# A change to a kernel

A Trainium2 kernel in raw Bass. Each change is traced through the code before it is run; then its result is given, and at the end why.

## The inputs

From the reference program:

~~~python
kernel_name = 'mk_macaron_d2_jaxref_r8_512e28'
~~~

The reference program's inputs, by name, type and shape:

~~~text
L0_attn_x: float32 [2, 512, 256]
L0_attn_Wq: float32 [256, 256]
L0_attn_bq: float32 [256]
L0_attn_Wk: float32 [64, 256]
L0_attn_bk: float32 [64]
L0_attn_Wv: float32 [64, 256]
L0_attn_bv: float32 [64]
L0_attn_Wo: float32 [256, 256]
L0_attn_bo: float32 [256]
L0_ffn_classifier_w: float32 [12, 256]
L0_ffn_e_score_correction_bias: float32 [12]
L0_ffn_gate_w: float32 [8, 128, 256]
L0_ffn_up_w: float32 [8, 128, 256]
L0_ffn_down_w: float32 [8, 256, 128]
L1_attn_W_qkvz: float32 [256, 12288]
L1_attn_W_ba: float32 [256, 64]
L1_attn_conv_weight: float32 [8192, 1, 4]
L1_attn_A_log: float32 [32]
L1_attn_dt_bias: float32 [32]
L1_attn_norm_weight: float32 [128]
L1_attn_W_out: float32 [4096, 256]
L1_ffn_gate_w: float32 [256, 8]
L1_ffn_gate_b: float32 [8]
L1_ffn_fc1_w: float32 [8, 256, 1024]
L1_ffn_fc1_b: float32 [8, 1024]
L1_ffn_fc2_w: float32 [8, 1024, 256]
L1_ffn_fc2_b: float32 [8, 256]
L1_ffn_alpha: float32 [8]
~~~

## The kernel

This version passes the check below. Parts that the changes do not touch are left out, as marked.

~~~python
from contextlib import ExitStack, contextmanager
import numpy as np
import concourse.bass as bass
from concourse import mybir
ALU = mybir.AluOpType
ACT = mybir.ActivationFunctionType
F32 = mybir.dt.float32
U32 = mybir.dt.uint32
BF16 = mybir.dt.bfloat16
AX_X = mybir.AxisListType.X
P = 128
BANK = 512
B, T, D = 2, 512, 256
NTOK = B * T
NT = NTOK // P
KD = D // P
# ... lines 17 to 20 left out
SLOT = 32
# ... lines 22 to 26 left out
C = 64
# ... lines 28 to 31 left out
NBC = NCH * B
BASE = 16
# ... lines 34 to 51 left out
class Model:
    def __init__(self, nc, ctx):
        self.nc = nc
        sb = lambda name, shape: ctx.enter_context(nc.sbuf_tensor(name, shape, F32))
        self.x = sb("x_res", [P, NT, D])
        self.xn = sb("xn", [P, NT, D])
        self.xnT = sb("xnT", [P, KD, NTOK])
# ... lines 59 to 64 left out
class LayerNorm:
    def __init__(self, nc, sem, m):
        self.nc, self.m = nc, m
        self.chain = sem("ln_chain")
# ... lines 69 to 73 left out
    def vector(self, dve):
# ... lines 75 to 85 left out
        for t in range(NT):
            nc.vector.tensor_scalar(m.xn[:, t, :], m.x[:, t, :], m.mv[:, t, 0:1], m.rstd[:, t:t + 1],
                                    ALU.subtract, ALU.mult).then_inc(self.xn_ready, 1)
    def tensor(self, pe, banks):
        m = self.m
        for t in range(NT):
# ... lines 92 to 94 left out
            for k in range(KD):
                last = pe.transpose(banks[t % 2][:, k * P:(k + 1) * P], m.xn[:, t, k * P:(k + 1) * P], m.ident[:])
# ... lines 97 to 133 left out
def moe_zero(nc, m, tag, clsT, bias, gateT, upT, downT, iota_in):
    with ExitStack() as ctx:
        sb = lambda name, shape, dt=F32: ctx.enter_context(nc.sbuf_tensor(f"{tag}_{name}", shape, dt))
        sem = ctx.enter_context(semaphores(nc, tag))
        ps = ctx.enter_context(nc.psum_tensor(f"{tag}_ps", [P, 8, BANK], F32))
# ... lines 139 to 147 left out
        ix = sb("ix", [P, NT, 8], U32)
# ... lines 149 to 153 left out
        down_w = [sb(f"down{s}", [P, D]) for s in range(2)]
# ... lines 155 to 166 left out
        chain_sem = sem("chain")
        H_FREE, Y_FREE, A_FREE = 2, 8, 2
        gate_b, up_b, y_b, r_b = [ps[:, i] for i in (0, 1)], [ps[:, i] for i in (2, 3)], [ps[:, i] for i in (4, 5)], ps[:, 6]
# ... lines 170 to 172 left out
        def _(sp):
# ... lines 174 to 176 left out
            with sp.Fori(0, STEPS) as i:
                for s in range(2):
                    sp.wait_ge(y_ready, i * 8 + (4 * s - 4 + Y_FREE))
                    e = 2 * i + s
                    sp.dma_start(gate_w[s][:], gateT[bass.ds(e, 1)].rearrange("a (k p) i -> p (a k) i", p=P)).then_inc(w_loaded[s], 16)
                    sp.dma_start(up_w[s][:], upT[bass.ds(e, 1)].rearrange("a (k p) i -> p (a k) i", p=P)).then_inc(w_loaded[s], 16)
                    sp.dma_start(down_w[s][:], downT[bass.ds(e, 1)].rearrange("a p d -> p (a d)")).then_inc(w_loaded[s], 16)
        @block.scalar
        def _(act):
            ln.scalar(act, y_b)
# ... lines 187 to 194 left out
        def _(pe):
            pe.sem_inc(y_ready, Y_FREE)
            ln.tensor(pe, y_b)
# ... lines 198 to 213 left out
            def down(i, u):
                pe.wait_ge(h_ready, i * UNITS + (u + 1 + H_FREE))
                for p in range(2):
                    pe.wait_ge(acc_done, i * 2 * UNITS + (2 * u + p - 1 + A_FREE))
                    for q in range(2):
                        last = pe.matmul(y_b[p][:, q * D:(q + 1) * D], h[u % 2][:, (2 * p + q) * P:(2 * p + q + 1) * P],
# ... lines 220 to 228 left out
        def _(dve):
# ... lines 230 to 238 left out
            nc.vector.tensor_tensor(logit[:], lg, wide(red), ALU.subtract).then_inc(shifted, 1)
# ... lines 240 to 248 left out
            for t in range(NT):
                nc.vector.scalar_tensor_tensor(out=m.x[:, t, :], in0=m.xn[:, t, :], scalar=zero_w[:, t:t + 1],
# ... lines 251 to 256 left out
            def accumulate(i, u):
                half = u % 2
                dve.wait_ge(acc_done, i * 2 * UNITS + (2 * u + A_FREE))
                for p in range(2):
                    dve.wait_ge(y_ready, i * 2 * UNITS + (2 * u + p + 1 + Y_FREE))
                    for q in range(2):
                        t = half * HT + 2 * p + q
                        last = nc.vector.scalar_tensor_tensor(
                            out=m.x[:, t, :], in0=y_b[p][:, q * D:(q + 1) * D],
                            scalar=w[:, bass.ds(2 * i + u // 2, 1), t], in1=m.x[:, t, :], op0=ALU.mult, op1=ALU.add)
                    last.then_inc(acc_done, 1)
            with dve.Fori(0, STEPS) as i:
                hidden(i, 0)
                for u in range(1, UNITS):
                    hidden(i, u)
# ... lines 272 to 285 stand in the diff
    ones = np.ones((P, P), np.float32)
    group, expert = r // E1, r % E1
    same = expert[:, None] == expert[None, :]
    groups = (same & (group[:, None] < group[None, :])).astype(np.float32)
    count = (expert[:, None] == np.arange(E1)[None, :]).astype(np.float32)
    e = np.arange(E1)
# ... lines 292 to 300 stand in the diff
        sem = ctx.enter_context(semaphores(nc, tag))
        ps = ctx.enter_context(nc.psum_tensor(f"{tag}_ps", [P, 8, BANK], F32))
        ln = LayerNorm(nc, sem, m)
        gw = sb("gw", [P, KD, E1])
        gbias = sb("gbias", [P, E1])
        alpha_b = sb("alpha_b", [P, E1])
        iota = sb("iota", [P, E1])
        b2 = sb("b2", [E1, D])
        route = sb("route", [P, R_WIDTH])
# ... lines 310 to 313 left out
        ix = sb("ix", [P, NT, 8], U32)
        ixf = sb("ixf", [P, NT, 2])
        hot = sb("hot", [P, 2, NT, E1])
        either = sb("either", [P, NT, E1])
        totals = sb("totals", [P, P])
        over = sb("over", [P, E1, E1 - 1])
        extra = sb("extra", [P, E1])
# ... lines 321 to 333 stand in the diff
        owner = sb("owner", [P, TILES - E1], mybir.dt.int32)
        wt = sb("wt", [P, NT, E1])
        w = sb("w", [P, 2 * NT])
        w1 = sb("w1", [P, E1, KD, F1])
        w2 = sb("w2", [P, E1, NF, D])
        b1 = sb("b1", [P, E1, NF])
        b1_now = [sb(f"b1_now{s}", [P, NF]) for s in range(2)]
        w1_now = sb("w1_now", [P, 2, KD, F1 // 2])
        xs = sb("xs", [P, RING, D])
        ys = sb("ys", [P, 3, D])
        xT = [sb(f"xT{s}", [P, KD, P]) for s in range(2)]
        wT = sb("wT", [E1, NTOK])
        hT = [m.xnT[:, s, :].rearrange("p (f n) -> p f n", f=NF) for s in range(2)]
        gathered = [m.xn, m.xnT[:].rearrange("p k n -> p (k n)").rearrange("p (t d) -> p t d", t=NT)]
# ... lines 348 to 356 left out
        place_ready = sem("place_ready")
# ... lines 358 to 360 left out
        token_ready = sem("token_ready")
        tokens_found = sem("tokens_found")
        tokens_ready = sem("tokens_ready")
        xs_loaded = [sem(f"xs_loaded{n}") for n in range(RING)]
# ... lines 365 to 368 left out
        b2_ready = sem("b2_ready")
        b2_added = sem("b2_added")
# ... lines 371 to 376 left out
        y_copied = sem("y_copied")
        ys_stored = [sem(f"ys_stored{n}") for n in range(3)]
        ys_back = [sem(f"ys_back{t}") for t in range(NT)]
        chain_sem = sem("chain")
        h_b, y_b, r_b, t_b = [ps[:, i] for i in range(4)], [ps[:, i] for i in (4, 5)], ps[:, 6], ps[:, 7]
# ... lines 382 to 384 left out
        tile_rows = lambda rows, n: rows[n * P:(n + 1) * P, :]
        @block.sync
        def _(sp):
# ... lines 388 to 391 left out
            sp.dma_start(route[:], route_in).then_inc(small_loaded, 16)
            sp.dma_start(b2[:], fc2_b).then_inc(small_loaded, 16)
            sp.dma_start(b1[:], fc1_b.rearrange("e p f -> p e f")).then_inc(small_loaded, 16)
            for e in range(E1):
                if e == 1:
                    sp.wait_ge(ln.xn_ready, NT)
# ... lines 398 to 425 stand in the diff
            act.wait_ge(shifted, 1)
            nc.scalar.activation(expd[:], logit[:], ACT.Exp).then_inc(exp_ready, 1)
            act.wait_ge(small_loaded, SMALL)
            act.wait_ge(owner_ready, 1)
            for i in range(TILES):
                bias = b1[:, i, :] if i < E1 else b1_now[i % 2][:]
                if i >= E1:
                    e = nc.scalar.value_load(owner[0:1, i - E1:i - E1 + 1], min_val=0, max_val=E1 - 1)
                    nc.scalar.activation(b1_now[i % 2][:], b1[:, bass.ds(e, 1), :].rearrange("p a f -> p (a f)"),
# ... lines 435 to 438 left out
                for half in range(2):
                    act.wait_ge(fc1_ready, 2 * i + half + 1)
                    for q in range(HT):
                        f = half * HT + q
                        last = nc.scalar.activation(hT[i % 2][:, f, :], h_b[2 * (i % 2) + half][:, q * P:(q + 1) * P], ACT.Gelu,
# ... lines 444 to 449 left out
        def _(pe):
            ln.tensor(pe, y_b)
# ... lines 452 to 456 left out
            last.then_inc(logits_ready, 1)
            pe.wait_ge(hot_ready, 2)
            picks = hot[:].rearrange("p r t e -> p (r t e)")
            pe.matmul(y_b[0][:, 0:P], picks, route[:, R_ONES:R_ONES + P], start=True, stop=True).then_inc(totals_ready, 1)
            pe.matmul(y_b[1][:, 0:P], route[:, R_BEFORE:R_BEFORE + P], picks, start=True, stop=False)
# ... lines 462 to 472 stand in the diff
            expert = {}
            def turn(i):
                pe.wait_ge(xs_loaded[i % RING], 16 * (i // RING + 1))
                if i >= 2:
                    pe.wait_ge(xT_copied, i - 1)
                for k in range(KD):
                    last = pe.transpose(x_b[i % 2][:, k * P:(k + 1) * P], xs[:, i % RING, k * P:(k + 1) * P], m.ident[:])
                last.then_inc(turned, 1)
            def first(i):
# ... lines 482 to 488 left out
                for half in range(2):
# ... lines 490 to 493 left out
                    for q in range(HT):
                        f = half * HT + q
                        for k in range(KD):
                            last = pe.matmul(h_b[2 * (i % 2) + half][:, q * P:(q + 1) * P], of(k, f), xT[i % 2][:, k, :],
                                             start=(k == 0), stop=(k == KD - 1))
                    last.then_inc(fc1_ready, 1)
            def second(i):
                of = (lambda f: w2[:, i, f, :]) if i < E1 else (
                    lambda f: w2[:, bass.ds(expert[i], 1), f, :].rearrange("p a d -> p (a d)"))
                pe.wait_ge(h_ready, 2 * (i + 1))
                if i >= 2:
                    pe.wait_ge(y_copied, i - 1)
                for f in range(NF):
                    last = pe.matmul(y_b[i % 2][:, 0:D], hT[i % 2][:, f, :], of(f), start=(f == 0), stop=(f == NF - 1))
# ... lines 508 to 510 left out
            for i in range(TILES):
                first(i)
                if i + 2 < TILES:
# ... lines 514 to 516 left out
            second(TILES - 1)
            pe.wait_ge(weights_ready, 1)
            pe.wait_ge(xT_copied, TILES)
# ... lines 520 to 523 left out
            for g in range(4):
                pe.wait_ge(wT_copied, g // 2 + 1)
                pe.wait_ge(h_ready, 2 * TILES)
                for q in range(2):
                    t = 2 * g + q
                    last = pe.matmul(h_b[g][:, q * D:(q + 1) * D], wT[:, t * P:(t + 1) * P], b2[:], start=True, stop=True)
                last.then_inc(b2_ready, 1)
        @block.vector
        def _(dve):
# ... lines 533 to 552 left out
            nc.vector.tensor_tensor(logit[:], logit[:], m8[:, :, 0:1].broadcast_to([P, NT, E1]), ALU.subtract).then_inc(shifted, 1)
            dve.wait_ge(totals_ready, 1)
            nc.vector.tensor_copy(totals[:], y_b[0][:, 0:P]).then_inc(totals_copied, 1)
# ... lines 556 to 558 left out
            rank = y_b[1][:, 0:P].rearrange("p (j e) -> p j e", j=2 * NT)
            number = y_b[1][:, P:P + E1]
            every = lambda a: a[:, None, :].broadcast_to([P, 2 * NT, E1])
            picked = hot[:].rearrange("p r t e -> p (r t) e")
            chain(nc.vector.tensor_tensor(over[:], number[:, :, None].broadcast_to([P, E1, E1 - 1]),
                                          route[:, None, R_STEPS:R_STEPS + E1 - 1].broadcast_to([P, E1, E1 - 1]), ALU.is_gt))
            chain(nc.vector.tensor_reduce(extra[:], over[:], AX_X, ALU.add))
            chain(nc.vector.tensor_tensor(lower[:], route[:, R_LOWER:R_LOWER + E1 * E1].rearrange("p (a b) -> p a b", a=E1),
# ... lines 567 to 570 left out
            chain(nc.vector.tensor_reduce(rank_f[:], held[:], AX_X, ALU.add))
            chain(nc.vector.tensor_tensor(above[:], each(rank_f), route[:, None, R_STEPS:R_STEPS + E1 - 1].broadcast_to([P, 2 * NT, E1 - 1]),
                                          ALU.is_ge))
            chain(nc.vector.tensor_reduce(tier[:], above[:], AX_X, ALU.add))
            chain(nc.vector.scalar_tensor_tensor(out=slot[:], in0=tier[:], scalar=-float(P), in1=rank_f[:], op0=ALU.mult, op1=ALU.add))
            chain(nc.vector.tensor_tensor(held[:], picked, every(first_extra), ALU.mult))
            chain(nc.vector.tensor_reduce(held_first[:], held[:], AX_X, ALU.add))
            by_pick = lambda a: a[:].rearrange("p (r t) -> p r t", r=2)
            chosen = ixf[:].rearrange("p t r -> p r t")
            chain(nc.vector.scalar_tensor_tensor(out=held_first[:], in0=held_first[:], scalar=float(E1 - 1), in1=tier[:], op0=ALU.add, op1=ALU.add))
            chain(nc.vector.tensor_tensor(by_pick(held_first), by_pick(held_first), chosen, ALU.subtract))
            chain(nc.vector.scalar_tensor_tensor(out=held_first[:], in0=tier[:], scalar=0.0, in1=held_first[:], op0=ALU.is_gt, op1=ALU.mult))
            chain(nc.vector.tensor_tensor(by_pick(tile_f), by_pick(held_first), chosen, ALU.add))
            over_tiles = lambda a: a[:, :, None].broadcast_to([P, 2 * NT, TILES])
            chain(nc.vector.tensor_tensor(in_tile[:], over_tiles(tile_f),
# ... lines 586 to 600 stand in the diff
            nc.vector.tensor_copy(owner[:], owner_f[:]).then_inc(owner_ready, 1)
            dve.wait_ge(exp_ready, 1)
            chain(nc.vector.tensor_tensor(expd[:], expd[:], either[:], ALU.mult))
            chain(nc.vector.tensor_reduce(red[:], expd[:], AX_X, ALU.add))
            chain(nc.vector.reciprocal(red[:], red[:]))
            chain(nc.vector.scalar_tensor_tensor(out=expd[:], in0=expd[:], scalar=0.5, in1=wide(red), op0=ALU.mult, op1=ALU.mult))
            nc.vector.tensor_tensor(wt[:], expd[:], row(alpha_b), ALU.mult).then_inc(weights_ready, 1)
            dve.wait_ge(weights_ready, 1)
            for r in range(2):
                chain(nc.vector.tensor_tensor(held[:, r * NT:(r + 1) * NT, :], hot[:, r], wt[:], ALU.mult))
            chain(nc.vector.tensor_reduce(w[:], held[:], AX_X, ALU.add))
            def copy_x(i):
# ... lines 613 to 615 left out
                nc.vector.tensor_copy(xT[i % 2][:].rearrange("p k n -> p (k n)"), x_b[i % 2][:, 0:D]).then_inc(xT_copied, 1)
            def copy_w1(i):
# ... lines 618 to 622 left out
                for half in range(2):
                    if i > E1:
                        dve.wait_ge(fc1_ready, 2 * (i - 1) + half + 1)
                    nc.vector.tensor_copy(w1_now[:, half], w1[:, bass.ds(e, 1), :, half * F1 // 2:(half + 1) * F1 // 2]
                                          .rearrange("p a k f -> p (a k) f")).then_inc(w1_copied, 1)
            def copy_y(i):
                dve.wait_ge(y_ready, i + 1)
                if i >= 3:
                    dve.wait_ge(ys_stored[i % 3], 16 * (i // 3))
                nc.vector.tensor_copy(ys[:, i % 3, :], y_b[i % 2][:, 0:D]).then_inc(y_copied, 1)
            copy_x(0)
            copy_x(1)
            for i in range(TILES):
                if i + 2 < TILES:
                    copy_x(i + 2)
                if i >= 1:
                    copy_y(i - 1)
# ... lines 640 to 650 stand in the diff
                    j = r * NT + t
                    chain(nc.vector.scalar_tensor_tensor(out=m.x[:, t, :], in0=gathered[r][:, t, :], scalar=w[:, j:j + 1],
                                                         in1=m.x[:, t, :], op0=ALU.mult, op1=ALU.add))
_CONSTS = {}
def host_constants():
    eye = np.eye(P, dtype=np.float32)
    iota = np.broadcast_to(np.arange(16, dtype=np.float32), (P, 16))
    r = np.arange(P)
    causal = np.where(r[:, None] >= r[None, :], 0.0, -2.0 ** 100).astype(np.float32)
    inv = (np.float32(10000.0) ** (-2.0 * np.arange(HD // 2, dtype=np.float32) / HD)).astype(np.float32)
    theta = np.arange(T, dtype=np.float32)[:, None] * inv[None, :]
    both = (np.cos(theta) + np.sin(theta)).astype(np.float32)
    both = np.concatenate([both, both], axis=1).T
    slot = np.zeros((SLOT, T), np.float32)
    slot[:HD] = both
    slot[HD] = 1.0
    rope = np.tile(slot, (HKV, 1))
# ... lines 668 to 671 left out
    tri = up.astype(np.float32)
    ones = np.ones((P, P), np.float32)
    last = (same & (t[:, None] == C - 1)).astype(np.float32)
    last0 = np.zeros((P, P), np.float32)
    last0[C - 1] = 1.0
    last1 = np.zeros((P, P), np.float32)
    last1[P - 1] = 1.0
    cap = np.where(up, CLIP, -1e4).astype(np.float32)
    masks = []
    for size in (2 * BASE, 4 * BASE):
# ... lines 682 to 684 left out
        masks.append((off | (eye > 0)).astype(np.float32))
    table = np.concatenate([eye, causal, tri, ones, last, last0, last1], axis=1)
    stacked = lambda full: np.concatenate([full[0:C, 0:C], full[C:P, C:P]], axis=0)
    eye16 = np.tile(np.eye(BASE, dtype=np.float32).reshape(1, BASE * BASE), (P, 1))
    compact = np.concatenate([stacked(a) for a in [eye, cap, tri - eye] + masks], axis=1)
    return {"c_table": np.ascontiguousarray(table), "c_iota": np.ascontiguousarray(iota), "c_rope": np.ascontiguousarray(rope),
            "c_compact": np.ascontiguousarray(compact), "c_eye16": eye16, "c_route": route_constants()}
# ... lines 692 to 705 left out
def attention(nc, m, tag, WqT, bq, WkT, bk, WvT, bv, WoT, bo, table, rope_in):
    with ExitStack() as ctx:
        sb = lambda name, shape, dt=F32: ctx.enter_context(nc.sbuf_tensor(f"{tag}_{name}", shape, dt))
        ps = ctx.enter_context(nc.psum_tensor(f"{tag}_ps", [P, 8, BANK], F32))
        qT = sb("qT", [P, REP, NTOK])
        kT = sb("kT", [P, NTOK])
        v = sb("v", [P, NT, HKV, SLOT])
        wo = sb("wo", [P, KD, D])
        bo_b = sb("bo_b", [P, D])
        mask = sb("mask", [P, P], BF16)
        ident = sb("ident", [P, P], BF16)
        with ExitStack() as ctx2:
# ... lines 718 to 720 left out
            wq_in = sb2("wq_in", [P, KD, D])
# ... lines 722 to 754 left out
            def _(pool):
# ... lines 756 to 769 left out
                nc.gpsimd.tensor_scalar(rope_q[:], rope[:], float(HD) ** -0.5, None, ALU.mult).then_inc(padded, 1)
# ... lines 771 to 813 left out
        with ExitStack() as ctx2:
# ... lines 815 to 820 left out
            zeroed, s_ready, max_ready, turned, q_ready, sT_ready, e_ready, p_ready, pv_ready, y_copied, y_turned, rden_ready, y_done = (
                sem(n) for n in ("zeroed", "s_ready", "max_ready", "turned", "q_ready", "sT_ready", "e_ready", "p_ready", "pv_ready",
                                 "y_copied", "y_turned", "rden_ready", "y_done"))
            block = ctx2.enter_context(nc.Block())
            y_b, aux = ps[:, 6], ps[:, 7]
# ... lines 826 to 828 left out
            slot = lambda place: ps[:, 2 * (place % 3):2 * (place % 3) + 2]
# ... lines 830 to 838 left out
            def _(pe):
# ... lines 840 to 842 left out
                def rows_of_scores(n):
                    pair, b, r, gp, t = item(n)
                    slot_free(rows_place(n))
                    for i in range(2):
                        rows = slice((2 * gp + i) * SLOT, (2 * gp + i + 1) * SLOT)
                        pe.matmul(slot(rows_place(n))[:, i, 0:(t + 1) * P], qT[rows, r, b * T + t * P:b * T + (t + 1) * P],
                                  kT[rows, b * T:b * T + (t + 1) * P], start=True, stop=False)
                    for i in range(2):
                        mm = pe.matmul(slot(rows_place(n))[:, i, t * P:(t + 1) * P], ident[:], mask[:], start=False, stop=True)
                    mm.then_inc(s_ready, 1)
                def keys_of_scores(n):
# ... lines 854 to 857 left out
                    for i in range(2):
                        rows = slice((2 * gp + i) * SLOT, (2 * gp + i + 1) * SLOT)
                        mm = pe.matmul(slot(keys_place(n))[:, i, 0:T - j * P], kT[rows, b * T + j * P:b * T + (j + 1) * P],
                                       qT[rows, r, b * T + j * P:(b + 1) * T], start=True, stop=True)
                    mm.then_inc(sT_ready, 1)
                def values(n):
                    pair, b, r, gp, j = item(n)
                    pe.wait_ge(p_ready, n + 1)
                    if n % (2 * HT) == 0 and pair:
                        pe.wait_ge(y_copied, pair)
                    for i in range(2):
                        g = 2 * gp + i
                        mm = pe.matmul(y_b[g * SLOT:(g + 1) * SLOT, j * P:T], v[:, b * HT + j, g, :], pT[n % PT_BUFS][:, i, 0:T - j * P],
# ... lines 871 to 881 left out
                def turn_y(pair):
                    pe.wait_ge(y_copied, pair + 1)
# ... lines 884 to 906 left out
            def _(act):
                def copy_y(pair):
# ... lines 909 to 911 left out
                    nc.scalar.activation(y_sb[pair % 2][:], y_b, ACT.Copy).then_inc(y_copied, 1)
                for n in range(ITEMS):
# ... lines 914 to 917 left out
                    nc.scalar.activation(pT[n % PT_BUFS][:, :, 0:T - j * P], slot(keys_place(n))[:, :, 0:T - j * P],
# ... lines 919 to 932 left out
            def _(dve):
                def maximum(n):
                    pair, b, r, gp, t = item(n)
                    dve.wait_ge(s_ready, n + 1)
                    nc.vector.tensor_reduce(neg_max[pair % 2][:, t, 2 * gp:2 * gp + 2, HD], slot(rows_place(n))[:, :, 0:(t + 1) * P],
# ... lines 938 to 943 left out
                def normalise(pair):
# ... lines 945 to 948 left out
                    y = m.xn[:, b * HT:(b + 1) * HT, :].rearrange("p t (g r d) -> p t g r d", g=HKV, r=REP)[:, :, :, r, :]
# ... lines 950 to 964 left out
        with ExitStack() as ctx2:
# ... lines 966 to 970 left out
            def _(pe):
                def turn(t):
                    if t >= 2:
                        pe.wait_ge(t_copied, t - 1)
                    for k in range(KD):
                        mm = pe.transpose(ps[:, 2 + t % 2, k * P:(k + 1) * P], m.xn[:, t, k * P:(k + 1) * P], m.ident[:])
                    mm.then_inc(t_ready, 1)
                turn(0)
                for t in range(NT):
# ... lines 980 to 984 left out
                    for k in range(KD):
                        mm = pe.matmul(ps[:, t % 2, 0:D], m.xnT[:, k, t * P:(t + 1) * P], wo[:, k, :], start=(k == 0), stop=(k == KD - 1))
# ... lines 987 to 995 left out
            def _(dve):
                nc.vector.tensor_tensor(m.x[:], m.x[:], bo_b[:, None, :].broadcast_to([P, NT, D]), ALU.add).then_inc(biased, 1)
                dve.wait_ge(biased, 1)
                for t in range(NT):
                    dve.wait_ge(o_ready, t + 1)
                    nc.vector.tensor_tensor(m.x[:, t, :], m.x[:, t, :], ps[:, t % 2, 0:D], ALU.add).then_inc(added, 1)
KINDS = 8
(K_BETA, K_NBETA, K_CUM, K_NGE, K_GE, K_KD, K_GL) = range(7)
def delta_gates(nc, m, tag, W_ba, A_log, dt_bias, table, cf, cum_rows):
    with ExitStack() as ctx:
        sb = lambda name, shape, dt=F32: ctx.enter_context(nc.sbuf_tensor(f"{tag}_{name}", shape, dt))
        sem = ctx.enter_context(semaphores(nc, tag))
        ps = ctx.enter_context(nc.psum_tensor(f"{tag}_ps", [P, 8, BANK], F32))
        ln = LayerNorm(nc, sem, m)
        wba = sb("wba", [P, KD, HK * 2 * GRP])
        tri, last, last0, last1 = (sb(n, [P, P]) for n in ("tri", "last", "last0", "last1"))
# ... lines 1012 to 1022 left out
        def _(sp):
# ... lines 1024 to 1031 left out
            for part in range(2):
                heads = slice(part * HK // 2, (part + 1) * HK // 2)
                for h in range(GRP):
                    sp.dma_start(cum_rows[h, heads].rearrange("k n t -> (k n) t"), by_row[:, part, h * C:(h + 1) * C]).then_inc(stored, 16)
            sp.wait_ge(stored, 16 * 2 * GRP)
        @block.tensor
        def _(pe):
# ... lines 1039 to 1055 left out
            for part in range(2):
                mm = pe.transpose(ps[:, 6, part * P:(part + 1) * P], cum_t[:, part * P:(part + 1) * P], m.ident[:])
# ... lines 1058 to 1074 left out
        def _(dve):
# ... lines 1076 to 1079 left out
            for h in range(GRP):
                for j in range(2):
                    src = ps[h * C:(h + 1) * C, j, :].rearrange("p (n k v) -> p k n v", k=HK, v=2 * GRP)
                    rows, cols = slice(h * C, (h + 1) * C), slice(8 * j, 8 * j + 8)
                    chain(nc.vector.tensor_copy(braw[rows, :, cols], src[:, :, :, h]))
                    chain(nc.vector.tensor_tensor(z[rows, :, cols], src[:, :, :, GRP + h],
                                                  dt[rows, :, None].broadcast_to([C, HK, 8]), ALU.add))
# ... lines 1087 to 1202 left out
def delta_net(nc, m, tag, W_qkvz, W_ba, conv_w, A_log, dt_bias, norm_w, W_out, table, compact, eye16_in):
    with ExitStack() as ctx:
# ... lines 1205 to 1209 left out
        sb = lambda name, shape, dt=F32: ctx.enter_context(nc.sbuf_tensor(f"{tag}_{name}", shape, dt))
        sem = ctx.enter_context(semaphores(nc, tag))
        ps = ctx.enter_context(nc.psum_tensor(f"{tag}_ps", [P, 8, BANK], F32))
# ... lines 1213 to 1227 left out
        ones = sb("ones", [P, 1])
# ... lines 1229 to 1236 left out
        two = lambda name: [sb(f"{name}{s}", [P, B, C]) for s in range(2)]
# ... lines 1238 to 1273 left out
        def wait(eng, name, count):
            if not (isinstance(count, int) and count <= 0):
                eng.wait_ge(s_[name], count + FREE)
# ... lines 1277 to 1289 left out
        part = lambda b: slice(b * P, (b + 1) * P)
# ... lines 1291 to 1293 left out
        whole = lambda t, b, c: t[:, b, c].rearrange("p h n -> p (h n)")
        @block.sync
        def _(sp):
# ... lines 1297 to 1313 left out
            def step(i, name, j, *a):
# ... lines 1315 to 1323 left out
                elif name == "spread":
                    wait(sp, "C_e", kh * 4 + 4)
                    for h in range(GRP):
                        for t in range(QUARTERS):
                            rows = slice(h * C + t * BASE, h * C + (t + 1) * BASE)
                            sp.dma_start(blocks_dram[h, t].rearrange("n r s -> r n s"),
                                         ge[f][rows, :, t * BASE:(t + 1) * BASE]).then_inc(ge_stored, 16)
# ... lines 1331 to 1334 left out
                elif name == "gather":
# ... lines 1336 to 1340 left out
                    for h in range(GRP):
                        for t in range(QUARTERS):
                            rows = slice(h * C + t * BASE, h * C + (t + 1) * BASE)
# ... lines 1344 to 1351 left out
        def _(pe):
            so_far = {"turn": 0, "gram": 0, "proj": 0, "turn_out": 0, "project_out": 0}
            last_proj = {"A": 0, "C": 0}
            def step(i, name, j, *a):
# ... lines 1356 to 1381 left out
                elif name == "norms":
# ... lines 1383 to 1392 left out
                    for c in range(NCH):
                        n = c * B + b
                        for h in range(GRP):
                            mm = pe.matmul(bB[h * C:(h + 1) * C, u * NBC + n:u * NBC + n + 1],
                                           sq[:, u, b, c * C:(c + 1) * C], ones[:], start=True, stop=True)
                    if b == B - 1:
                        mm.then_inc(s_["sq_sum" if u else "ss_r"], 1)
                elif name == "turn":
# ... lines 1401 to 1406 left out
                    for b in range(B):
                        pe.transpose(bA[:, part(b)], k_twice(f, b, c), m.ident[:])
                    for b in range(B):
                        mm = pe.transpose(bA[:, part(2 + b)], whole(vv[f], b, c), m.ident[:])
                    mm.then_inc(s_["A_r"], 1)
                elif name == "gram":
# ... lines 1413 to 1418 left out
                    for n in range(2 * B):
                        mm = pe.matmul(bC[:, part(n)], k_twice(f, n % B, c + n // B), q_and_k(f, n % B, c + n // B), start=True, stop=True)
# ... lines 1421 to 1453 left out
                elif name == "read_state":
                    c, = a
                    if c:
                        f = j % 2
                        wait(pe, "S_r", stateful(i, j, c))
                        for b in range(B):
                            for h in range(GRP):
                                mm = pe.matmul(bank[0][half(h), part(b)], qkk[f][:, b, c, 1], state[:, b, h, :], start=True, stop=True)
                        mm.then_inc(s_["PK_r"], 1)
                        for b in range(B):
                            for h in range(GRP):
                                mm = pe.matmul(bank[1][half(h), part(2 + b)], qkk[f][:, b, c, 0], state[:, b, h, :], start=True, stop=True)
                        mm.then_inc(s_["PQ_r"], 1)
                elif name == "new_values":
# ... lines 1468 to 1475 left out
                    for b in range(B):
                        for h in range(GRP):
                            mm = pe.matmul(bF[half(h), part(b)], winv[c % 4][half(h), b, :], right[half(h), b, :], start=True, stop=True)
                    mm.then_inc(s_["V_r"], 1)
                elif name == "update":
# ... lines 1481 to 1483 left out
                    if c < NCH - 1:
                        if c:
                            wait(pe, "qs_r", stateful(i, j, c))
                        for b in range(B):
                            for h in range(GRP):
                                rows = slice(h * C, (h + 1) * C)
                                mm = pe.matmul(bank[h][:, part(b)], kdk[c % 4][rows, b, :], vp[rows, b, :], start=True, stop=True)
                        mm.then_inc(s_["SP_r"], 1)
                    for b in range(B):
                        for h in range(GRP):
                            mm = pe.matmul(bF[half(h), part(2 + b)], of_chunk(intra[f], c)[half(h), b, :], vp[half(h), b, :],
                                           start=True, stop=True)
                    mm.then_inc(s_["I_r"], 1)
                elif name == "turn_out":
# ... lines 1498 to 1503 left out
                    for k in range(4):
                        mm = pe.transpose(bB[:, part(k)], o[j % 2][:, 2 * n + k // B, k % B, :], m.ident[:])
# ... lines 1506 to 1525 left out
        def _(act):
            copy = lambda out, in_, **kw: nc.scalar.activation(out, in_, ACT.Copy, **kw)
            def step(i, name, j, *a):
# ... lines 1529 to 1575 left out
                elif name == "turn":
# ... lines 1577 to 1582 left out
                    for b in range(B):
                        copy(kdk[c % 4][:, b, :], bA[:, part(b)], scale=col(cf[f], K_KD, c, b))
                    for b in range(B):
                        last = copy(vt[c % 4][:, b, :], bA[:, part(2 + b)], scale=col(cf[f], C_KNORM, c, b))
# ... lines 1587 to 1600 left out
                elif name == "read_state":
                    c, = a
                    if c:
                        wait(act, "PQ_r", stateful(i, j, c))
                        wait(act, "of_r", chunk(i, j, c))
                        for b in range(B):
                            last = copy(qs[:, b, :], bank[1][:, part(2 + b)], scale=col(cf[f], K_GE, c, b))
                        last.then_inc(s_["qs_r"], 1)
                elif name == "new_values":
# ... lines 1610 to 1613 left out
                    for b in range(B):
                        last = copy(vp[:, b, :], bF[:, part(b)], scale=col(cf[f], C_BETA2, c, b))
# ... lines 1616 to 1642 left out
        def _(pool):
            def step(i, name, j, *a):
# ... lines 1645 to 1649 left out
                elif name == "shares":
                    wait(pool, "cf_r", kh + 1)
                    wait(pool, "st_r", kh + 1)
                    for n in range(2):
                        rows = slice(n * NBC // 2, (n + 1) * NBC // 2)
                        shares = cf[f][:, C_NBETA2, rows][:, :, None].broadcast_to([P, NBC // 2, C])
                        nc.gpsimd.tensor_tensor(nbs[:, rows], nbs[:, rows], shares, ALU.mult).then_inc(s_["EN_r"], 1)
# ... lines 1657 to 1671 left out
            nc.gpsimd.memset(ones[:], 1.0).then_inc(pad, 1)
# ... lines 1673 to 1675 left out
        def _(dve):
# ... lines 1677 to 1682 left out
            def chain(i, j, instruction):
                link(instruction)
                chained(i)
# ... lines 1686 to 1688 left out
            def step(i, name, j, *a):
# ... lines 1690 to 1710 left out
                elif name == "norms" and a == (1, B - 1):
                    wait(dve, "sq_sum", kh + 1)
                    nc.vector.tensor_scalar(cf[f][:, C_QEPS, :], bB[:, NBC:2 * NBC], 1e-6, float(DK) * 1e-6, ALU.add,
                                            ALU.mult).then_inc(s_["qm_r"], 1)
                elif name == "coefs":
# ... lines 1716 to 1718 left out
                    nc.vector.tensor_copy(cf[f][:, 0:KINDS, :], coef[:, bass.ds(kh, 1)].rearrange("p a k n -> p (a k) n"))
# ... lines 1720 to 1724 left out
                elif name == "rows":
                    dve.wait_ge(row_loaded, kh * 32 + 32)
                    wait(dve, "E_x", kh)
                    nc.vector.tensor_tensor(x0[:], x0[:], down_head(coef[:, kh, K_CUM, :]), ALU.subtract).then_inc(s_["row_r"], 1)
# ... lines 1729 to 1743 left out
                elif name == "base":
                    stage, = a
                    rows = BASE - 2
                    bounds = [rows, rows - 3, rows - 7, rows - 11, 0]
                    made = [kh * (2 * rows) + (1 + 2 * (rows - bounds[stage]) if stage else 0)]
# ... lines 1749 to 1783 left out
                elif name == "read_state":
                    c, = a
                    if c:
# ... lines 1787 to 1789 left out
                        for b in range(B):
                            last = nc.vector.scalar_tensor_tensor(out=wv[:, b, :], in0=bank[0][:, part(b)], scalar=col(cf[f], K_NGE, c, b),
# ... lines 1792 to 1829 left out
                    xs = m.x[:].rearrange("p (b t) d -> p b t d", b=B)[:, q, n, :]
                    nc.vector.tensor_tensor(xs, xs, projected, ALU.add).then_inc(s_["y_done"], 1)
            start_counts(dve, dve_sems)
            dve.wait_ge(const_loaded, 16 * CONSTS)
            run(dve, step)
def build(nc, a, out, stages=range(6)):
# ... lines 1836 to 1842 stand in the diff
            elif s == 1:
                attention(nc, m, "at", a["WqT"], a["bq"], a["WkT"], a["bk"], a["WvT"], a["bv"], a["WoT"], a["bo"],
                          a["c_table"], a["c_rope"])
            elif s in (3, 5):
                moe_gelu(nc, m, f"g{s}", a["gate"], a["gate_b"], a["fc1"], a["fc1_b"], a["fc2"], a["fc2_b"], a["alpha"],
                         a["c_iota"], a["c_route"], xn_rows, ys_rows)
# ... lines 1849 to 1852 left out
def layouts(i):
    turned = lambda w: np.ascontiguousarray(np.swapaxes(w, -1, -2))
# ... lines 1855 to 1857 left out
    out = {
# ... lines 1859 to 1862 left out
        "W_qkvz": i["L1_attn_W_qkvz"], "W_ba": i["L1_attn_W_ba"], "conv": np.concatenate([qk, vv], axis=2),
# ... lines 1864 to 1870 left out
    return {k: np.ascontiguousarray(v) for k, v in out.items()}
def kernel(**inputs):
# ... lines 1873 to 1876 left out
    for name, a in layouts(inputs).items():
        arrays[f"in_{name}_dram"] = a
        args[name] = nc.dram_tensor(f"in_{name}_dram", a.shape, mybir.dt.from_np(a.dtype), kind="ExternalInput").ap()
    out = nc.dram_tensor("out_0_dram", (B, T, D), F32, kind="ExternalOutput").ap()
    build(nc, args, out)
    return run_bass_kernel_spmd(nc, [arrays], core_ids=[0]).results[0]["out_0_dram"]
~~~

## The check

Each version is built for the chip and then run in the instruction-level simulator with its race detector on. The run must end, and the outputs must be finite and agree with the reference within bounds. A version can fail by a data race, a semaphore race, a deadlock, NaN or inf, wrong values, a read of memory that it has not written, or a refusal by the build. The simulator fills memory that was never written with NaN and refuses most reads of bytes that still belong to an earlier tile.

## Change 1, to the kernel above

~~~diff
--- before.py
+++ after.py
@@ -272,14 +272,15 @@
                     accumulate(i, u - 1)
                 accumulate(i, UNITS - 1)
 TILES = E1 + NTOK * 2 // P - 1
-SLOTS = TILES * P
 RING = 6
 (R_BEFORE, R_ONES, R_GROUP) = (0, P, 2 * P)
 R_STEPS = 3 * P + E1
 R_LOWER, R_INDEX = R_STEPS + E1 - 1, R_STEPS + E1 - 1 + E1 * E1
 R_SLOT = R_INDEX + TILES
 R_PART, R_TILE = R_SLOT + P, R_SLOT + P + 1
-R_WIDTH = R_TILE + 2 * NT
+R_BACK = R_TILE + 2 * NT
+R_WIDTH = R_BACK + 2 * NT
+SPARE = 2 * NTOK
 def route_constants():
     r = np.arange(P)
     before = (r[:, None] < r[None, :]).astype(np.float32)
@@ -292,9 +293,10 @@
     lower = (e[None, :] < e[:, None]).reshape(-1)
     rows = np.concatenate([P * np.arange(1, E1), lower, np.arange(TILES), r]).astype(np.float32)
     tile = np.tile(P * np.arange(NT), 2).astype(np.float32)
+    back = (SPARE - NTOK * (np.arange(2 * NT) // NT)).astype(np.float32)
     spread = lambda a: np.broadcast_to(a, (P, len(a)))
     part = r[:, None].astype(np.float32)
-    return np.ascontiguousarray(np.concatenate([before, ones, groups, count, spread(rows), part, spread(tile)], axis=1))
+    return np.ascontiguousarray(np.concatenate([before, ones, groups, count, spread(rows), part, spread(tile), spread(back)], axis=1))
 def moe_gelu(nc, m, tag, gate, gate_bias, fc1, fc1_b, fc2, fc2_b, alpha, iota_in, route_in, xn_rows, ys_rows):
     with ExitStack() as ctx:
         sb = lambda name, shape, dt=F32: ctx.enter_context(nc.sbuf_tensor(f"{tag}_{name}", shape, dt))
@@ -321,13 +323,14 @@
         lower = sb("lower", [P, E1, E1])
         first_extra = sb("first_extra", [P, E1])
         held = sb("held", [P, 2 * NT, E1])
-        rank_f, tier, slot, held_first, tile_f, place_f = (sb(n, [P, 2 * NT]) for n in (
-            "rank_f", "tier", "slot", "held_first", "tile_f", "place_f"))
+        rank_f, tier, slot, held_first, tile_f = (sb(n, [P, 2 * NT]) for n in (
+            "rank_f", "tier", "slot", "held_first", "tile_f"))
         above = sb("above", [P, 2 * NT, E1 - 1])
-        place_u = sb("place_u", [P, 2 * NT], U32)
+        place_f = sb("place_f", [P, TILES])
+        place_u = sb("place_u", [P, TILES], U32)
         in_slot = sb("in_slot", [P, 2 * NT, P], BF16)
         in_tile = sb("in_tile", [P, 2 * NT, TILES])
-        token = sb("token", [P, 2 * NT, 2, TILES], BF16)
+        token = sb("token", [P, 2 * NT, 3, TILES], BF16)
         token_u = sb("token_u", [P, TILES], U32)
         passed = sb("passed", [P, TILES - E1, E1 - 1])
         owner_f = sb("owner_f", [P, TILES - E1])
@@ -398,28 +401,32 @@
                     sp.dma_start(xn_rows.rearrange("(t p) d -> p t d", p=P), m.xn[:]).then_inc(xn_stored, 16)
                 sp.dma_start(w1[:, e], fc1[e].rearrange("(k p) f -> p k f", p=P)).then_inc(w_loaded[e], 16)
                 sp.dma_start(w2[:, e], fc2[e].rearrange("(f p) d -> p f d", p=P)).then_inc(w_loaded[e], 16)
-            for i in range(TILES):
-                sp.wait_ge(y_copied, i + 1)
-                sp.dma_start(tile_rows(ys_rows, i), ys[:, i % 3, :]).then_inc(ys_stored[i % 3], 16)
+            sp.wait_ge(y_copied, TILES)
             for n in range(3):
                 sp.wait_ge(ys_stored[n], 16 * ((TILES - n + 2) // 3))
+            for t in range(NT):
+                for r in range(2):
+                    sp.dma_start(gathered[r][:, t, :], tile_rows(ys_rows, r * NT + t)).then_inc(ys_back[t], 16)
         @block.gpsimd
         def _(pool):
             pool.wait_ge(xn_stored, 16)
             pool.wait_ge(tokens_ready, 1)
-            for i in range(TILES):
+            def fetch(i):
                 if i >= RING:
                     pool.wait_ge(turned, i - RING + 1)
                 nc.gpsimd.indirect_dma_start(xs[:, i % RING, :], None, xn_rows,
                                              bass.IndirectOffsetOnAxis(ap=token_u[:, i:i + 1], axis=0)).then_inc(xs_loaded[i % RING], 16)
+            def put_back(i):
+                pool.wait_ge(y_copied, i + 1)
+                nc.gpsimd.indirect_dma_start(ys_rows, bass.IndirectOffsetOnAxis(ap=place_u[:, i:i + 1], axis=0),
+                                             ys[:, i % 3, :], None).then_inc(ys_stored[i % 3], 16)
+            for i in range(RING):
+                fetch(i)
             pool.wait_ge(place_ready, 1)
-            for n in range(3):
-                pool.wait_ge(ys_stored[n], 16 * ((TILES - n + 2) // 3))
-            for t in range(NT):
-                for r in range(2):
-                    j = r * NT + t
-                    nc.gpsimd.indirect_dma_start(gathered[r][:, t, :], None, ys_rows,
-                                                 bass.IndirectOffsetOnAxis(ap=place_u[:, j:j + 1], axis=0)).then_inc(ys_back[t], 16)
+            for i in range(TILES):
+                if i + RING < TILES:
+                    fetch(i + RING)
+                put_back(i)
         @block.scalar
         def _(act):
             ln.scalar(act, y_b)
@@ -462,11 +469,11 @@
             pe.wait_ge(totals_copied, 1)
             pe.matmul(y_b[1][:, 0:P], totals[:], route[:, R_GROUP:R_GROUP + P], start=False, stop=True)
             pe.matmul(y_b[1][:, P:P + E1], totals[:], route[:, R_GROUP + P:R_GROUP + P + E1], start=True, stop=True).then_inc(ranks_ready, 1)
-            pe.wait_ge(token_ready, 2)
+            pe.wait_ge(token_ready, 3)
             for j in range(2 * NT):
                 if j % 4 == 0:
                     pe.wait_ge(in_slot_ready, j // 4 + 1)
-                last = pe.matmul(y_b[0][:, 0:2 * TILES], in_slot[:, j, :], token[:, j].rearrange("p a n -> p (a n)"),
+                last = pe.matmul(y_b[0][:, 0:3 * TILES], in_slot[:, j, :], token[:, j].rearrange("p a n -> p (a n)"),
                                  start=(j == 0), stop=(j == 2 * NT - 1))
             last.then_inc(tokens_found, 1)
             pe.wait_ge(owner_ready, 1)
@@ -586,15 +593,17 @@
                                           route[:, None, R_INDEX:R_INDEX + TILES].broadcast_to([P, 2 * NT, TILES]), ALU.is_equal))
             nc.vector.tensor_scalar(token[:, :, 0, :], in_tile[:], route[:, R_PART:R_PART + 1], None, ALU.mult).then_inc(token_ready, 1)
             nc.vector.tensor_tensor(token[:, :, 1, :], in_tile[:], over_tiles(route[:, R_TILE:R_TILE + 2 * NT]), ALU.mult).then_inc(token_ready, 1)
+            nc.vector.tensor_tensor(token[:, :, 2, :], in_tile[:], over_tiles(route[:, R_BACK:R_BACK + 2 * NT]), ALU.mult).then_inc(token_ready, 1)
             for q in range(4):
                 four = slice(4 * q, 4 * q + 4)
                 nc.vector.tensor_tensor(in_slot[:, four, :], slot[:, four, None].broadcast_to([P, 4, P]),
                                         route[:, None, R_SLOT:R_SLOT + P].broadcast_to([P, 4, P]), ALU.is_equal).then_inc(in_slot_ready, 1)
-            chain(nc.vector.scalar_tensor_tensor(out=place_f[:], in0=tile_f[:], scalar=float(P), in1=slot[:], op0=ALU.mult, op1=ALU.add))
-            nc.vector.tensor_copy(place_u[:], place_f[:]).then_inc(place_ready, 1)
             dve.wait_ge(tokens_found, 1)
-            chain(nc.vector.tensor_copy(in_tile[:, 0:2, :], y_b[0][:, 0:2 * TILES].rearrange("p (a n) -> p a n", a=2)))
+            chain(nc.vector.tensor_copy(in_tile[:, 0:3, :], y_b[0][:, 0:3 * TILES].rearrange("p (a n) -> p a n", a=3)))
             nc.vector.tensor_tensor(token_u[:], in_tile[:, 0, :], in_tile[:, 1, :], ALU.add).then_inc(tokens_ready, 1)
+            chain(nc.vector.scalar_tensor_tensor(out=place_f[:], in0=in_tile[:, 0, :], scalar=float(SPARE), in1=in_tile[:, 1, :],
+                                                 op0=ALU.add, op1=ALU.add))
+            nc.vector.tensor_tensor(place_u[:], place_f[:], in_tile[:, 2, :], ALU.subtract).then_inc(place_ready, 1)
             chain(nc.vector.tensor_tensor(passed[:], first_extra[:, None, 1:E1].broadcast_to([P, TILES - E1, E1 - 1]),
                                           route[:, R_INDEX:R_INDEX + TILES - E1, None].broadcast_to([P, TILES - E1, E1 - 1]), ALU.is_le))
             chain(nc.vector.tensor_reduce(owner_f[:], passed[:], AX_X, ALU.add))
@@ -640,11 +649,11 @@
                 if E1 <= i + 1 < TILES:
                     copy_w1(i + 1)
             copy_y(TILES - 1)
+            for g in range(4):
+                dve.wait_ge(b2_ready, g + 1)
+                two = m.x[:, 2 * g:2 * g + 2, :].rearrange("p t d -> p (t d)")
+                nc.vector.tensor_tensor(two, two, h_b[g], ALU.add).then_inc(b2_added, 1)
             for t in range(NT):
-                if t % 2 == 0:
-                    dve.wait_ge(b2_ready, t // 2 + 1)
-                    two = m.x[:, t:t + 2, :].rearrange("p t d -> p (t d)")
-                    nc.vector.tensor_tensor(two, two, h_b[t // 2], ALU.add).then_inc(b2_added, 1)
                 dve.wait_ge(b2_added, t // 2 + 1)
                 dve.wait_ge(ys_back[t], 32)
                 for r in range(2):
@@ -1836,7 +1845,7 @@
     with ExitStack() as ctx:
         m = Model(nc, ctx)
         load_inputs(nc, m, a["x"], const(a["c_table"], C_EYE))
-        xn_rows, ys_rows = (nc.dram_tensor(f"{n}_rows", (rows, D), F32).ap() for n, rows in (("xn", NTOK), ("ys", SLOTS)))
+        xn_rows, ys_rows = (nc.dram_tensor(f"{n}_rows", (rows, D), F32).ap() for n, rows in (("xn", NTOK), ("ys", SPARE + P)))
         for s in stages:
             if s in (0, 2):
                 moe_zero(nc, m, f"f{s}", a["clsT"], a["cbias"], a["gateT"], a["upT"], a["downT"], a["c_iota"])
~~~

### Trace

1. The diff in order.
   - Constants: `SLOTS` goes; `R_BACK`, `SPARE = 2 * NTOK` and a `back` part of the route table arrive.
   - Buffers: `place_f` and `place_u` become `[P, TILES]`; `token` goes from 2 to 3 planes.
   - sync: the ordered stores of `ys` go; after the waits it loads `gathered[r][:, t, :]` from `ys_rows`, raising `ys_back[t]`.
   - gpsimd: six fetches, a wait on `place_ready`, then a fetch and an indirect scatter `put_back(i)` in turn.
   - tensor: `token_ready` 3, and `y_b[0]` columns 0 to `3 * TILES`.
   - vector: a third `token` plane, `place_f` and `place_u` from the matmul result, and the b2 adds in a loop of their own.
   - DRAM: `ys_rows` has `SPARE + P` rows.

2. Sizes. `picks` fills 128 columns as 2·NT·E1 with NT = 8, so E1 = 8 and TILES = 8 + 16 - 1 = 23. `SPARE` is 2048 and `ys_rows` has 2176 rows. `R_TILE + 2 * NT` is where `spread(tile)` ended, so `spread(back)` begins at `R_BACK` and fills the new 16 columns. The matmul output is 69 fp32 columns, inside one 512-column bank.

3. SBUF growth: route 64 bytes, `token` 16·23·2 = 736, the place pair 56, together 856 bytes per partition. The large printed buffers are `w1` and `w2` at 64 KiB each if F1 is 1024, `x`, `xn`, `xnT` at 24 KiB together, `w1_now` at 8, and others of a few KiB. Some declarations are left out, so no full total is formed; these leave room for 856 bytes.

4. Are the new numbers exact? `back` is 2048 for r = 0 and 1024 for r = 1, tile is at most 896, part at most 127. All are representable in BF16, and the sums are made in fp32 PSUM. A picked slot gives `SPARE + part + 128t - back`, hence part + 128t + 1024r. For part 5, t 3, r 1 that is 2048 + 5 + 384 - 1024 = 1413. The read-back uses `tile_rows(ys_rows, r * NT + t)`, row 11·128 + 5 = 1413. The mapping agrees.

5. What does an empty slot give? Its row in the matmul is zero in all three planes, so place is 2048 + 0 + 0 - 0 = 2048. There are 23·128 - 2048 = 896 empty slots. Each of them, on whatever partition and in whatever tile, names row 2048. The extra P rows are not spread over: no partition number is added to an empty place. The address is in bounds.

6. Vector hazards. The third token product reads `in_tile`, which `chain(nc.vector.tensor_copy(in_tile[:, 0:3, :]...` later overwrites. Between them stand `token_ready` 3 on tensor, its matmuls, `tokens_found`, and `dve.wait_ge(tokens_found, 1)`. That orders the overwrite. `place_f` goes through `chain`, as `in_tile` does, before `place_u` reads it; the body of this `chain` is left out. `place_u` is written before `place_ready` is raised, and gpsimd waits on it before the first scatter.

7. Can gpsimd and the others stall one another? Fetches 0 to 5 need nothing from `turned`. In the loop at i = 0, fetch(6) waits `turned` 1 and put_back(0) waits `y_copied` 1. Vector makes `copy_y(0)` in its trip 1, after `copy_x(3)`, which needs tile 3, already fetched. At i = 10, fetch(16) needs `turned` 11 and put_back(10) needs `copy_y(10)`, which follows `copy_x(13)`; fetch(13) was issued at i = 7. `copy_y(10)` also needs store 7, issued earlier. At i = 22 there is no fetch. The printed waits form no cycle.

8. Counts on `ys_stored`: `copy_y(i)` waits 16·(i // 3), so store i - 3 is finished before its slot of `ys` is rewritten and before the next increment of that semaphore can be issued. The final waits on sync are 8, 8 and 7 times 16, matching 23 stores by i % 3. No mixed increments meet here.

9. Sync writes `gathered[0]` (`m.xn`) and `gathered[1]` (`m.xnT`, also `hT`). It first waits `y_copied` 23, so all second matmuls have read `hT`, and all `ys_stored`. `ys_back[t]` gets 16 twice, and vector waits for 32. The load of `ys_rows` is ordered after all scatters, and rows 0 to 2047 are each covered once since each token has two picks.

10. The b2 loop: each group waits `b2_ready` g + 1, adds `h_b[g]`, and raises `b2_added`; the gathered adds wait `b2_added` t // 2 + 1. The same bytes keep their order.

11. Now the scatters against each other. put_back(i) waits only `pool.wait_ge(y_copied, i + 1)`. What orders put_back(i) and put_back(i + 1)? Store i is awaited first in `copy_y(i + 3)`, so only stores three apart are ordered. Stores i, i + 1 and i + 2 are in flight together, on one queue. The Trainium skill, in its DMA page, says that two DMAs through one engine are not ordered in their writes and that only the completion semaphore orders them. The old stores went to `tile_rows(ys_rows, i)`, which were disjoint, so no wait was needed.

12. Do neighbouring tiles share a row? Each tile with an empty slot writes row 2048. The 896 empty slots need at least 7 of 23 tiles. Partly filled last tiles of experts and unused tiles at the end all qualify: with three unused tiles, 20, 21 and 22 each write row 2048 from up to 128 partitions. Only very special counts would keep every such pair three or more apart. If indirect writes are instead counted over their whole declared target `ys_rows`, each adjacent pair meets regardless. Inside one scatter the row is also repeated; the same skill page asks for unique indices within one DMA.

13. Does it reach the values? Row 2048 is never read back, and empty slots hold finite results computed from token 0's row. So the output would be right; the fault is an unordered write to the same DRAM row. How the detector treats scattered addresses is not printed, which leaves some chance that it stays silent.

14. Forecast: the mapping, counts, waits and read-back hold. The first fault to be met is a write-write data race on `ys_rows`, at the shared spare row 2048, between successive `put_back` scatters that no semaphore orders. A pass remains possible only if that unused row goes unchecked.

Verdict before the run: it fails with a data race (chance of passing: 36 in 100).

### Result

The version failed with a data race.

~~~text
RaceCondition: Single-core race (core 0)
WRITE(ys_rows) without proper synchronization with prior op WRITE(ys_rows) that updates g3_ys_stored1 to 64, but this WRITE only waited on g3_ys_stored1 >= 48. Both are SDMA packets (numbered per (queue, engine) ring, over the whole run, in the order their producers registered them): prior is packets on SWDGE queue 0 (qPoolDynamic) engines 0,1,2,3,4,5,6,7,8,9,10,11,12,13,14,15 (#27 on engine 0); current is packets on SWDGE queue 0 (qPoolDynamic) engines 8,9,10,11,12,13,14,15 (#31 on engine 0): the two DMAs spray these bytes over their engines differently (or the simulator does not know which e [cut]
Prior Instruction I-3067 :  PL DMACopy out=[dt.float32@ys_rows_set:[[256, 2176], [1, 256]]] in=[dt.float32@g3_ys_set+256:[[768, 128], [1, 256]], dt.uint32@g3_place_u_set+10:[[23, 128], [1, 1]], R[Pool_last_index_3065]] queue=qPoolDynamic mode=Copy oob_is_err=True cce_op=AluOpType.bypass single_packet=False ant_dge_precooked=False  update:S[g3_ys_stored1]+=16
Current Instruction I-3083 :  PL DMACopy out=[dt.float32@ys_rows_set:[[256, 2176], [1, 256]]] in=[dt.float32@g3_ys_set:[[768, 128], [1, 256]], dt.uint32@g3_place_u_set+12:[[23, 128], [1, 1]], R[Pool_last_index_3081]] queue=qPoolDynamic mode=Copy oob_is_err=True cce_op=AluOpType.bypass single_packet=False ant_dge_precooked=False  update:S[g3_ys_stored0]+=16
~~~

## Trying a fix

Steps 11 and 12 found it: `put_back(10)` raises `g3_ys_stored1` to 64, while `put_back(12)` follows only its 48; their empty slots likely share row 2048. A separate row for every empty slot also mends the repeats within one scatter, which waits between scatters would leave.

~~~diff
--- before.py
+++ after.py
@@ -602,6 +602,11 @@
             chain(nc.vector.tensor_copy(in_tile[:, 0:3, :], y_b[0][:, 0:3 * TILES].rearrange("p (a n) -> p a n", a=3)))
             nc.vector.tensor_tensor(token_u[:], in_tile[:, 0, :], in_tile[:, 1, :], ALU.add).then_inc(tokens_ready, 1)
-            chain(nc.vector.scalar_tensor_tensor(out=place_f[:], in0=in_tile[:, 0, :], scalar=float(SPARE), in1=in_tile[:, 1, :],
+            chain(nc.vector.scalar_tensor_tensor(out=place_f[:], in0=route[:, R_INDEX:R_INDEX + TILES], scalar=float(P),
+                                                 in1=route[:, R_PART:R_PART + 1].broadcast_to([P, TILES]), op0=ALU.mult, op1=ALU.add))
+            chain(nc.vector.scalar_tensor_tensor(out=place_f[:], in0=in_tile[:, 2, :], scalar=0.0, in1=place_f[:],
+                                                 op0=ALU.is_equal, op1=ALU.mult))
+            chain(nc.vector.scalar_tensor_tensor(out=place_f[:], in0=in_tile[:, 0, :], scalar=float(SPARE), in1=place_f[:],
                                                  op0=ALU.add, op1=ALU.add))
+            chain(nc.vector.tensor_tensor(place_f[:], place_f[:], in_tile[:, 1, :], ALU.add))
             nc.vector.tensor_tensor(place_u[:], place_f[:], in_tile[:, 2, :], ALU.subtract).then_inc(place_ready, 1)
             chain(nc.vector.tensor_tensor(passed[:], first_extra[:, None, 1:E1].broadcast_to([P, TILES - E1, E1 - 1]),
@@ -1846,5 +1851,5 @@
         m = Model(nc, ctx)
         load_inputs(nc, m, a["x"], const(a["c_table"], C_EYE))
-        xn_rows, ys_rows = (nc.dram_tensor(f"{n}_rows", (rows, D), F32).ap() for n, rows in (("xn", NTOK), ("ys", SPARE + P)))
+        xn_rows, ys_rows = (nc.dram_tensor(f"{n}_rows", (rows, D), F32).ap() for n, rows in (("xn", NTOK), ("ys", SPARE + TILES * P)))
         for s in stages:
             if s in (0, 2):
~~~

A picked slot has 1024 or 2048 in plane 2, so its place is unchanged. An empty slot has exact zero there and gets 2048 + 128i + p, at most 4991 of 4992 rows. All scatter rows are then distinct, and SBUF does not grow. The added operations rely on `chain`, whose body is left out. A detector that takes the whole declared target would still fail, though the pair 10 and 12 speaks against that. Chance of passing: 84 in 100.

The patched version passed the check.

The run confirms that distinct rows cure the race, and that the check follows the rows written and not the whole target. It does not show whether a repeat inside one scatter alone would have failed, nor was the patched version run on a chip. No wait is added, so neighbouring scatters stay unordered as the change had them. The cost is three more vector operations in each call of `moe_gelu` and 2816 more DRAM rows in `ys_rows`; the unseen `chain` was relied on.

## Why change 1 failed

The deciding rule is on the Trainium skill's DMA page: two DMAs through one engine or queue are not ordered in their writes. Distinct rows need no such order. The message does not print the row, but the patch moves only the places of empty slots and enlarges `ys_rows` to hold them, so its pass bears out the shared row 2048.

On a chip the write order is open too, but the read-back takes rows 0 to 2047, each written once per call. Row 2048 is never read, so by the code the output would not be harmed (not run). The old stores were protected by disjoint `tile_rows(ys_rows, i)`.

The trace in hindsight. Steps 11 and 12 decided it and hold: the missing order between neighbouring stores, and the row that empty slots share. Recounted and agreeing: 856 bytes of growth, 896 empty slots, row 1413, final waits of 8, 8 and 7 times 16.

Two conditionals in step 12 were guesses. Counting over the whole declared target is ruled out: the patched version leaves neighbouring scatters unordered and passes. Which tiles have empty slots depends on the inputs. Step 13's doubt, whether an unread row is checked, is settled: it is. The repeated row inside one scatter, named in step 12, is gone from the patched version. Steps 3 and 6 leaned on left-out declarations and the unseen body of `chain`.

To carry over. When plain stores to disjoint rows become indirect scatters, work out where the unused entries point. If several DMAs that can be in flight together send them to one row, give each entry a row of its own, or make each DMA wait on the earlier one's completion semaphore, even when that row is never read. Waits do not order repeats inside one DMA; separate rows remove them.
